# A change to a kernel

A Trainium2 kernel in Tile for eight cores. Each change is traced through the code before it is run; then its result is given, and at the end why.

## The inputs

From the reference program:

~~~python
kernel_name = 'mk_macaron_d1_jaxref_r8_1d2403'
_drawn_inputs = setup_float32
def setup_float32(seed: int=0):
    np.random.seed(seed)
    _w = jnp.asarray
    def _L0_attn_setup():
        import jax, jax.numpy as jnp
        import numpy as np
        FP32_EPS = 1.1920929e-07
        def rms_norm(x):
            return x * jax.lax.rsqrt(jnp.mean(x * x, axis=-1, keepdims=True) + FP32_EPS)
        key = jax.random.key(0)
        k1, k2, k3, k4 = jax.random.split(key, 4)
        n_embd, n_qkv = (128, 128)
        B, T = (4, 1024)
        def casted_init(k, out_f, in_f):
            s = 3.0 ** 0.5 * in_f ** (-0.5)
            return jax.random.uniform(k, (out_f, in_f), jnp.float32, -s, s)
        return {'x': jax.random.normal(k1, (B, T, n_embd), jnp.float32), 'w_qkv': casted_init(k2, 3 * n_qkv, n_embd), 'w_swiglu': casted_init(k3, 2 * n_embd, n_qkv), 'w_out': casted_init(k4, n_embd, n_embd)}
    _L0_attn_in = _L0_attn_setup()
    def _L0_ffn_setup():
        import jax, jax.numpy as jnp
        import numpy as np
        B, S, D, F, E, NS, K = (2, 128, 128, 512, 8, 8, 2)
        FS = F // NS
        key = jax.random.key(0)
        ks = jax.random.split(key, 8)
        scale = 0.02
        return {'hidden_states': jax.random.normal(ks[0], (B, S, D), jnp.float32), 'gate_W': jax.random.normal(ks[1], (E, D), jnp.float32) * scale, 'w1_e': jax.random.normal(ks[2], (E, D, F), jnp.float32) * scale, 'w3_e': jax.random.normal(ks[3], (E, D, F), jnp.float32) * scale, 'w2_e': jax.random.normal(ks[4], (E, F, D), jnp.float32) * scale, 'w1_s': jax.random.normal(ks[5], (NS, D, FS), jnp.float32) * scale, 'w3_s': jax.random.normal(ks[6], (NS, D, FS), jnp.float32) * scale, 'w2_s': jax.random.normal(ks[7], (NS, FS, D), jnp.float32) * scale}
    _L0_ffn_in = _L0_ffn_setup()
    _d = {'L0_attn_x': _L0_attn_in['x'], 'L0_attn_w_qkv': _L0_attn_in['w_qkv'], 'L0_attn_w_swiglu': _L0_attn_in['w_swiglu'], 'L0_attn_w_out': _L0_attn_in['w_out'], 'L0_ffn_gate_W': _L0_ffn_in['gate_W'], 'L0_ffn_w1_e': _L0_ffn_in['w1_e'], 'L0_ffn_w3_e': _L0_ffn_in['w3_e'], 'L0_ffn_w2_e': _L0_ffn_in['w2_e'], 'L0_ffn_w1_s': _L0_ffn_in['w1_s'], 'L0_ffn_w3_s': _L0_ffn_in['w3_s'], 'L0_ffn_w2_s': _L0_ffn_in['w2_s']}
    _x0 = _d['L0_attn_x']
    _d['L0_attn_x'] = jax.random.normal(jax.random.fold_in(jax.random.key(0), 1), (16, 256, 128), dtype=_x0.dtype)
    del _x0
    return _d
def setup_float32(seed=0):
    import zlib
    import numpy as np
    out = dict(_drawn_inputs(seed))
    spreads = {}
    factors = {'L0_attn_w_qkv': 5.879,
     'L0_attn_w_swiglu': 5.195,
     'L0_attn_w_out': 5.105,
     'L0_ffn_gate_W': 8.0,
     'L0_ffn_w1_e': 8.0,
     'L0_ffn_w3_e': 8.0,
     'L0_ffn_w2_e': 8.0,
     'L0_ffn_w1_s': 8.0,
     'L0_ffn_w3_s': 8.0,
     'L0_ffn_w2_s': 8.0}
    for name, (base, spread) in spreads.items():
        noise = np.random.default_rng([zlib.crc32(name.encode()), seed]).standard_normal(out[name].shape)
        drawn = base * np.exp(spread * noise) if base else spread * noise
        out[name] = jnp.asarray(drawn.astype(out[name].dtype))
    for name, factor in factors.items():
        out[name] = (out[name] * factor).astype(out[name].dtype)
    return out
def setup_inputs():
    return {k: jnp.asarray(v).astype(jnp.bfloat16) for k, v in setup_float32(0).items()}
~~~

## The kernel

This version passes the check below. Lines that stand in the diff are not repeated here, as marked.

~~~python
import math
from concourse import mybir
F32 = mybir.dt.float32
BF16 = mybir.dt.bfloat16
ACT = mybir.ActivationFunctionType
ALU = mybir.AluOpType
# ... lines 7 to 12 stand in the diff
    nc = tc.nc
    x_in = ins["L0_attn_x"]
# ... lines 15 to 26 stand in the diff
        nc.sync.dma_start(out=xb[:, 0:1], in_=xv[:, 0:1])
        gw_r = cp.tile([8, 128], BF16, name="gw_r")
        nc.sync.dma_start(out=gw_r[:], in_=ins["L0_ffn_gate_W"][:, :])
        w1s = cp.tile([128, 8, 64], BF16, name="w1s")
        w3s = cp.tile([128, 8, 64], BF16, name="w3s")
        w2s = cp.tile([128, 4, 128], BF16, name="w2s")
        nc.sync.dma_start(out=w1s[:], in_=ins["L0_ffn_w1_s"].rearrange("n d f -> d n f"))
        nc.sync.dma_start(out=w3s[:], in_=ins["L0_ffn_w3_s"].rearrange("n d f -> d n f"))
        nc.sync.dma_start(out=xb[:, 1:4], in_=xv[:, 1:4])
        nc.sync.dma_start(out=w2s[:], in_=ins["L0_ffn_w2_s"].rearrange("n f d -> (n f) d").rearrange("(p c) d -> p c d", c=4))
        w1g, w3g, w2g = {}, {}, {}
        wdram = (ins["L0_ffn_w1_e"], ins["L0_ffn_w3_e"], ins["L0_ffn_w2_e"])
        watt_r = cp.tile([128, 6, 128], BF16, name="watt_r")
        for e in range(8):
            t1 = cp.tile([128, 512], BF16, name=f"w1_{e}")
            t3 = cp.tile([128, 512], BF16, name=f"w3_{e}")
            t2 = cp.tile([128, 4, 128], BF16, name=f"w2_{e}")
            nc.sync.dma_start(out=t1[:], in_=wdram[0][e])
            nc.sync.dma_start(out=t3[:], in_=wdram[1][e])
            nc.sync.dma_start(out=t2[:], in_=wdram[2][e].rearrange("(p c) d -> p c d", c=4))
            w1g[e], w3g[e], w2g[e] = t1, t3, t2
        nc.sync.dma_start(out=watt_r[:, 0:3], in_=ins["L0_attn_w_qkv"].rearrange("(c p) d -> p c d", p=128))
        nc.sync.dma_start(out=watt_r[:, 3:5], in_=ins["L0_attn_w_swiglu"].rearrange("(c p) d -> p c d", p=128))
        nc.sync.dma_start(out=watt_r[:, 5], in_=ins["L0_attn_w_out"][:, :])
        ident = cp.tile([128, 128], BF16, name="ident")
        triu = cp.tile([128, 128], BF16, name="triu")
        ones = cp.tile([128, 128], BF16, name="ones")
        nc.vector.memset(ones[:], 1.0)
        nc.gpsimd.affine_select(out=ident[:], in_=ones[:], pattern=[[-1, 128]], compare_op=ALU.is_equal, fill=0.0, base=0, channel_multiplier=1)
        negh = cp.tile([128, 2], F32, name="negh")
        nc.vector.memset(negh[:], -0.5)
        neg1 = cp.tile([128, 8], F32, name="neg1")
        nc.vector.memset(neg1[:], -1.0)
        qkeps = cp.tile([128, 2], F32, name="qkeps")
        nc.vector.memset(qkeps[:, 0:1], 4.0 * EPS2)
        nc.vector.memset(qkeps[:, 1:2], 16.0 * EPS2)
        nc.gpsimd.affine_select(out=triu[:], in_=ones[:], pattern=[[1, 128]], compare_op=ALU.is_ge, fill=0.0, base=0, channel_multiplier=-1)
        gw_ps = pm.tile([128, 8], BF16, name="m")
        nc.tensor.transpose(gw_ps[:], gw_r[:], ident[:8, :8])
# ... lines 66 to 267 stand in the diff
~~~

## The check

Each version is built for the chip and then run in the instruction-level simulator with its race detector on. The run must end, and the outputs must be finite and agree with the reference within bounds. A version can fail by a data race, a semaphore race, a deadlock, NaN or inf, wrong values, a read of memory that it has not written, or a refusal by the build. The simulator fills memory that was never written with NaN and refuses most reads of bytes that still belong to an earlier tile. Tile gives a tile its slot at its first write; tiles of one tag take their slots in the order in which the code first writes them, while other ready work may be reordered; a deadlock over slots is found when the kernel is built.

## Change 1, to the kernel above

~~~diff
--- before.py
+++ after.py
@@ -7,6 +7,69 @@
 EPS = 1e-5
 EPS2 = 1.1920929e-07
 NCH = 4
+NB = {"h": 2, "u": 2, "acc": 1, "m": 3}
+OFF = (3, 6)
+PE, AC, DV, PL = "PE", "Activation", "DVE", "Pool"
+SEND = {PE: 0.21, AC: 0.17, DV: 0.18, PL: 0.10, "DMA": 0.0}
+class Op:
+    __slots__ = ("eng", "dur", "fn", "deps", "prio", "alloc", "frees", "end", "pending", "ready", "users", "at")
+class Sched:
+    def __init__(self):
+        self.ops = []
+    def add(self, eng, dur, fn, deps=(), prio=0.0, alloc=None, frees=(), at=0.0):
+        op = Op()
+        op.eng, op.dur, op.fn, op.prio = eng, dur, fn, (prio, len(self.ops))
+        op.deps = [d for d in deps if d is not None]
+        op.alloc, op.frees, op.end, op.users, op.at = alloc, list(frees), None, [], at
+        op.ready = at
+        op.pending = len(op.deps)
+        for d in op.deps:
+            d.users.append(op)
+        self.ops.append(op)
+        return op
+    def run(self):
+        free = {k: [0.0] * n for k, n in NB.items()}
+        clock = {PE: 0.0, AC: 0.0, DV: 0.0, PL: 0.0}
+        pool = {e: [o for o in self.ops if o.eng == e and o.pending == 0] for e in clock}
+        order = []
+        left = len(self.ops)
+        while left:
+            best = None
+            for e, ops in pool.items():
+                t = clock[e]
+                for o in ops:
+                    s = max(t, o.ready)
+                    if o.alloc:
+                        if not free[o.alloc]:
+                            continue
+                        s = max(s, min(free[o.alloc]))
+                    key = (s, o.prio)
+                    if best is None or key < best[0]:
+                        best = (key, o, s)
+            assert best is not None, "no operation can start"
+            _, o, s = best
+            pool[o.eng].remove(o)
+            o.end = s + o.dur
+            clock[o.eng] = o.end
+            if o.alloc:
+                free[o.alloc].remove(min(free[o.alloc]))
+            for k in o.frees:
+                free[k].append(o.end + SEND[o.eng])
+            for u in o.users:
+                lag = SEND[o.eng] if (o.eng != PE or u.eng != PE) else 0.0
+                if o.eng == u.eng and o.eng in (AC, DV):
+                    lag = 0.13
+                if u.eng == PL and o.eng != PL:
+                    lag += 0.05
+                u.ready = max(u.ready, o.end + lag)
+                u.pending -= 1
+                if u.pending == 0:
+                    pool[u.eng].append(u)
+            order.append((s, len(order), o))
+            left -= 1
+        for _, _, o in order:
+            o.fn()
+        return max(clock.values())
 def input_shard_spec():
     return {"L0_attn_x": (("core_a", "core_b", "hbm"), None, None)}
 def kernel(tc, ins, outs):
@@ -15,12 +78,12 @@
     out = outs[0]
     with (
         tc.sbuf_pool(name="const", bufs=1) as cp,
-        tc.sbuf_pool(name="work", bufs=4) as wp,
-        tc.sbuf_pool(name="hot", bufs=4) as hp,
-        tc.psum_pool(name="psh", bufs=2) as ph,
-        tc.psum_pool(name="psu", bufs=3) as pu,
-        tc.psum_pool(name="psa", bufs=1) as pa,
-        tc.psum_pool(name="psm", bufs=2) as pm,
+        tc.sbuf_pool(name="work", bufs=8) as wp,
+        tc.sbuf_pool(name="hot", bufs=6) as hp,
+        tc.psum_pool(name="psh", bufs=NB["h"]) as ph,
+        tc.psum_pool(name="psu", bufs=NB["u"]) as pu,
+        tc.psum_pool(name="psa", bufs=NB["acc"]) as pa,
+        tc.psum_pool(name="psm", bufs=NB["m"]) as pm,
     ):
         xb = cp.tile([128, NCH, 128], BF16, name="xb")
         xv = x_in.rearrange("s (j p) d -> p (s j) d", p=128)
@@ -66,202 +129,313 @@
         gwT = cp.tile([128, 8], BF16, name="gwT")
         nc.vector.tensor_copy(gwT[:], gw_ps[:])
         nc.vector.tensor_scalar(out=w2s[:], in0=w2s[:], scalar1=0.03125, scalar2=None, op0=ALU.mult)
-        def stats(x, extra):
-            st = wp.tile([128, 6], F32, name="st")
-            mv = wp.tile([128, 2], F32, name="mv")
-            nc.vector.bn_stats(st[:], x)
-            nc.vector.bn_aggr(mv[:], st[:])
+        S = Sched()
+        T = {}
+        def tl(pool, shape, dt, name):
+            return pool.tile(shape, dt, name=name)
+        def vop(eng, dur, key, pool, shape, dt, emit, deps, prio, tag=None, **kw):
+            def fn():
+                if key is not None:
+                    T[key] = pool.tile(shape, dt, name=tag or key)
+                emit()
+            return S.add(eng, dur, fn, deps, prio, **kw)
+        def stats(k, x, extra, prio, deps):
             n = 2 if extra else 1
-            ve = wp.tile([128, 2], F32, name="ve")
-            nc.vector.tensor_scalar(out=ve[:, 0:1], in0=mv[:, 1:2], scalar1=EPS, scalar2=None, op0=ALU.add)
-            if extra:
-                nc.vector.tensor_scalar(out=ve[:, 1:2], in0=mv[:, 1:2], scalar1=1.0 + EPS2, scalar2=EPS2 * EPS, op0=ALU.mult, op1=ALU.add)
-            rs = wp.tile([128, 2], F32, name="rs")
-            nc.gpsimd.tensor_tensor(out=rs[:, 0:n], in0=ve[:, 0:n], in1=negh[:, 0:n], op=ALU.pow)
-            return mv, rs
-        def transposed(src, name, pool):
-            ps = pm.tile([128, 128], BF16, name="m")
-            nc.tensor.transpose(ps[:], src, ident[:])
-            sb = pool.tile([128, 128], BF16, name=name)
-            nc.scalar.copy(out=sb[:], in_=ps[:])
-            return sb
-        def prep(x, tag):
-            mv, rs = stats(x, False)
-            xn = wp.tile([128, 128], BF16, name="xn")
-            nc.vector.tensor_scalar(out=xn[:], in0=x, scalar1=mv[:, 0:1], scalar2=rs[:, 0:1], op0=ALU.subtract, op1=ALU.mult)
-            xnT = transposed(xn[:], f"xnT{tag}", cp)
-            lg = pm.tile([128, 8], F32, name="m")
-            nc.tensor.matmul(lg[:], lhsT=xnT[:], rhs=gwT[:], start=True, stop=True)
-            mx = wp.tile([128, 8], F32, name="mx")
-            nc.vector.max(out=mx[:], in_=lg[:])
-            z = wp.tile([128, 8], F32, name="z")
-            nc.vector.tensor_scalar(out=z[:], in0=lg[:], scalar1=mx[:, 0:1], scalar2=-0.5, op0=ALU.subtract, op1=ALU.mult)
-            t = wp.tile([128, 8], F32, name="t")
-            nc.scalar.activation(out=t[:], in_=z[:], func=ACT.Tanh)
-            a = wp.tile([128, 8], F32, name="a")
-            nc.vector.tensor_scalar(out=a[:], in0=t[:], scalar1=1.0, scalar2=None, op0=ALU.add)
-            r = wp.tile([128, 8], F32, name="r")
-            nc.vector.reciprocal(r[:], a[:])
-            ex = wp.tile([128, 8], F32, name="ex")
-            sm = wp.tile([128, 1], F32, name="sm")
-            nc.vector.scalar_tensor_tensor(out=ex[:], in0=r[:], scalar=2.0, in1=neg1[:], op0=ALU.mult, op1=ALU.add, accum_out=sm[:])
-            rsm = wp.tile([128, 1], F32, name="rsm")
-            nc.vector.reciprocal(rsm[:], sm[:])
-            g0 = wp.tile([128, 8], F32, name="g0")
-            nc.vector.scalar_tensor_tensor(out=g0[:], in0=lg[:], scalar=mx[:, 1:2], in1=ex[:], op0=ALU.is_ge, op1=ALU.mult)
-            gt = wp.tile([128, 8], BF16, name="gt")
-            nc.vector.tensor_scalar(out=gt[:], in0=g0[:], scalar1=rsm[:, 0:1], scalar2=0.25, op0=ALU.mult, op1=ALU.mult)
-            xg = cp.tile([128, 8, 128], BF16, name=f"xg{tag}")
+            def f1():
+                T[k + "st"] = wp.tile([128, 6], F32, name="st")
+                nc.vector.bn_stats(T[k + "st"][:], x())
+            o1 = S.add(DV, 0.202, f1, deps, prio)
+            def f2():
+                T[k + "mv"] = wp.tile([128, 2], F32, name="mv")
+                nc.vector.bn_aggr(T[k + "mv"][:], T[k + "st"][:])
+            o2 = S.add(DV, 0.075, f2, [o1], prio)
+            def f3():
+                mv = T[k + "mv"]
+                ve = T[k + "ve"] = wp.tile([128, 2], F32, name="ve")
+                nc.vector.tensor_scalar(out=ve[:, 0:1], in0=mv[:, 1:2], scalar1=EPS, scalar2=None, op0=ALU.add)
+                if extra:
+                    nc.vector.tensor_scalar(out=ve[:, 1:2], in0=mv[:, 1:2], scalar1=1.0 + EPS2, scalar2=EPS2 * EPS, op0=ALU.mult, op1=ALU.add)
+            o3 = S.add(DV, 0.07 * n, f3, [o2], prio)
+            def f4():
+                rs = T[k + "rs"] = wp.tile([128, 2], F32, name="rs")
+                nc.gpsimd.tensor_tensor(out=rs[:, 0:n], in0=T[k + "ve"][:, 0:n], in1=negh[:, 0:n], op=ALU.pow)
+            return S.add(PL, 0.345 + 0.16 * n, f4, [o3], prio)
+        def transposed(k, src, prio, deps):
+            def f1():
+                T[k + "ps"] = pm.tile([128, 128], BF16, name="m")
+                nc.tensor.transpose(T[k + "ps"][:], src(), ident[:])
+            o1 = S.add(PE, 0.066, f1, deps, prio, alloc="m")
+            def f2():
+                T[k] = cp.tile([128, 128], BF16, name=k)
+                nc.scalar.copy(out=T[k][:], in_=T[k + "ps"][:])
+            return S.add(AC, 0.158, f2, [o1], prio, frees=["m"])
+        def prep(k, x, prio, deps):
+            o = stats(k, x, False, prio, deps)
+            def f():
+                T[k + "xn"] = wp.tile([128, 128], BF16, name="xn")
+                nc.vector.tensor_scalar(out=T[k + "xn"][:], in0=x(), scalar1=T[k + "mv"][:, 0:1], scalar2=T[k + "rs"][:, 0:1], op0=ALU.subtract, op1=ALU.mult)
+            oxn = S.add(DV, 0.256, f, [o], prio)
+            oT = transposed(k + "xnT", lambda: T[k + "xn"][:], prio, [oxn])
+            def f():
+                T[k + "lg"] = pm.tile([128, 8], F32, name="m")
+                nc.tensor.matmul(T[k + "lg"][:], lhsT=T[k + "xnT"][:], rhs=gwT[:], start=True, stop=True)
+            o = S.add(PE, 0.03, f, [oT], prio, alloc="m")
+            def f():
+                lg = T[k + "lg"]
+                mx = T[k + "mx"] = wp.tile([128, 8], F32, name="mx")
+                nc.vector.max(out=mx[:], in_=lg[:])
+                z = T[k + "z"] = wp.tile([128, 8], F32, name="z")
+                nc.vector.tensor_scalar(out=z[:], in0=lg[:], scalar1=mx[:, 0:1], scalar2=-0.5, op0=ALU.subtract, op1=ALU.mult)
+                mk = T[k + "mk"] = wp.tile([128, 8], F32, name="mk")
+                nc.vector.tensor_scalar(out=mk[:], in0=lg[:], scalar1=mx[:, 1:2], scalar2=0.25, op0=ALU.is_ge, op1=ALU.mult)
+            o = S.add(DV, 0.5, f, [o], prio, frees=["m"])
+            def f():
+                t = T[k + "t"] = wp.tile([128, 8], F32, name="t")
+                nc.scalar.activation(out=t[:], in_=T[k + "z"][:], func=ACT.Tanh)
+            o = S.add(AC, 0.1, f, [o], prio)
+            def f():
+                a = wp.tile([128, 8], F32, name="a")
+                nc.vector.tensor_scalar(out=a[:], in0=T[k + "t"][:], scalar1=1.0, scalar2=None, op0=ALU.add)
+                r = wp.tile([128, 8], F32, name="r")
+                nc.vector.reciprocal(r[:], a[:])
+                ex = wp.tile([128, 8], F32, name="ex")
+                sm = wp.tile([128, 1], F32, name="sm")
+                nc.vector.scalar_tensor_tensor(out=ex[:], in0=r[:], scalar=2.0, in1=neg1[:], op0=ALU.mult, op1=ALU.add, accum_out=sm[:])
+                rsm = wp.tile([128, 1], F32, name="rsm")
+                nc.vector.reciprocal(rsm[:], sm[:])
+                gt = T[k + "gt"] = wp.tile([128, 8], BF16, name="gt")
+                nc.vector.scalar_tensor_tensor(out=gt[:], in0=ex[:], scalar=rsm[:, 0:1], in1=T[k + "mk"][:], op0=ALU.mult, op1=ALU.mult)
+            o = S.add(DV, 1.0, f, [o], prio)
+            xo_ = []
             for eg in range(2):
-                dg = wp.tile([128, 4, 128], BF16, name="dg")
-                nc.gpsimd.tensor_tensor(
-                    out=dg[:],
-                    in0=ident[:].unsqueeze(1).broadcast_to([128, 4, 128]),
-                    in1=gt[:, eg * 4:eg * 4 + 4].unsqueeze(2).broadcast_to([128, 4, 128]),
-                    op=ALU.mult)
-                xg_ps = pm.tile([128, 4, 128], F32, name="m")
-                nc.tensor.matmul(xg_ps[:], lhsT=xn[:], rhs=dg[:], start=True, stop=True)
-                nc.scalar.copy(out=xg[:, eg * 4:eg * 4 + 4], in_=xg_ps[:])
-            return xnT, xg
+                def f(eg=eg):
+                    if eg == 0:
+                        T[k + "xg"] = cp.tile([128, 8, 128], BF16, name=k + "xg")
+                    dg = T[k + f"dg{eg}"] = wp.tile([128, 4, 128], BF16, name="dg")
+                    nc.gpsimd.tensor_tensor(
+                        out=dg[:],
+                        in0=ident[:].unsqueeze(1).broadcast_to([128, 4, 128]),
+                        in1=T[k + "gt"][:, eg * 4:eg * 4 + 4].unsqueeze(2).broadcast_to([128, 4, 128]),
+                        op=ALU.mult)
+                o1 = S.add(PL, 0.995, f, [o], prio)
+                def f(eg=eg):
+                    ps = T[k + f"xgp{eg}"] = pm.tile([128, 4, 128], F32, name="m")
+                    nc.tensor.matmul(ps[:], lhsT=T[k + "xn"][:], rhs=T[k + f"dg{eg}"][:], start=True, stop=True)
+                o2 = S.add(PE, 0.263, f, [o1], prio, alloc="m")
+                def f(eg=eg):
+                    nc.scalar.copy(out=T[k + "xg"][:, eg * 4:eg * 4 + 4], in_=T[k + f"xgp{eg}"][:])
+                xo_.append(S.add(AC, 0.478, f, [o2], prio, frees=["m"]))
+            return oT, xo_
         w1sf = w1s[:].rearrange("p n f -> p (n f)")
         w3sf = w3s[:].rearrange("p n f -> p (n f)")
-        class Stream:
-            pend = []
-        def second(item):
-            g, w2, acc, first, last, fin = item
-            for c in range(4):
-                nc.tensor.matmul(acc[:], lhsT=g[:, c], rhs=w2[:, c], start=first and c == 0, stop=last and c == 3)
-            if fin is not None:
-                fin(acc)
-        def ffn(xnT, xg, fin):
-            acc = None
-            for e in [-1] + list(range(8)):
+        st = {"step": 0, "prevS": None}
+        def ffn(k, oT, oxg, wat):
+            ostart = None
+            for b in range(9):
+                e = b - 1
+                p = 1000.0 + st["step"]
+                st["step"] += 1
                 if e < 0:
-                    w1, w3, w2, mv3 = w1sf, w3sf, w2s, xnT[:]
+                    w1, w3, w2 = w1sf, w3sf, w2s
                 else:
-                    w1, w3, w2, mv3 = w1g[e][:], w3g[e][:], w2g[e], xg[:, e]
+                    w1, w3, w2 = w1g[e][:], w3g[e][:], w2g[e]
                 w1 = w1.rearrange("p (q c) -> p c q", c=4)
                 w3 = w3.rearrange("p (q c) -> p c q", c=4)
-                h = ph.tile([128, 4, 128], F32, name="h")
-                u = pu.tile([128, 4, 128], F32, name="u")
-                for c in range(4):
-                    nc.tensor.matmul(h[:, c], lhsT=w1[:, c], rhs=xnT[:], start=True, stop=True)
-                for c in range(4):
-                    nc.tensor.matmul(u[:, c], lhsT=w3[:, c], rhs=mv3, start=True, stop=True)
-                sg = hp.tile([128, 4, 128], BF16, name="sg")
-                nc.scalar.activation(out=sg[:], in_=h[:], func=ACT.Silu)
-                g = hp.tile([128, 4, 128], BF16, name="g")
-                nc.vector.tensor_tensor(out=g[:], in0=sg[:], in1=u[:], op=ALU.mult)
-                Stream.pend.append([g, w2, acc, e < 0, e == 7, fin if e == 7 else None])
-                if len(Stream.pend) > 2:
-                    it = Stream.pend[0]
-                    if it[3]:
-                        it[2] = pa.tile([128, 128], F32, name="acc")
-                        Stream.acc = it[2]
-                    it[2] = Stream.acc
-                    second(Stream.pend.pop(0))
-        def flush():
-            while Stream.pend:
-                it = Stream.pend.pop(0)
-                it[2] = Stream.acc
-                second(it)
+                kk = f"{k}_{b}"
+                at = wat[b]
+                def f(kk=kk, w1=w1):
+                    h = T[kk + "h"] = ph.tile([128, 4, 128], F32, name="h")
+                    for c in range(4):
+                        nc.tensor.matmul(h[:, c], lhsT=w1[:, c], rhs=T[k + "xnT"][:], start=True, stop=True)
+                oh = S.add(PE, 0.263, f, [oT], p, alloc="h", at=at)
+                def f(kk=kk, w3=w3, e=e):
+                    u = T[kk + "u"] = pu.tile([128, 4, 128], F32, name="u")
+                    mv3 = T[k + "xnT"][:] if e < 0 else T[k + "xg"][:, e]
+                    for c in range(4):
+                        nc.tensor.matmul(u[:, c], lhsT=w3[:, c], rhs=mv3, start=True, stop=True)
+                ou = S.add(PE, 0.263, f, [oT, oh, None if e < 0 else oxg[e // 4]], p, alloc="u", at=at + 0.4)
+                def f(kk=kk):
+                    sg = T[kk + "sg"] = hp.tile([128, 4, 128], BF16, name="sg")
+                    nc.scalar.activation(out=sg[:], in_=T[kk + "h"][:], func=ACT.Silu)
+                osg = S.add(AC, 0.478, f, [oh], p, frees=["h"])
+                if b in OFF:
+                    def f(kk=kk):
+                        uc = T[kk + "uc"] = hp.tile([128, 4, 128], BF16, name="uc")
+                        nc.scalar.copy(out=uc[:], in_=T[kk + "u"][:])
+                    ouc = S.add(AC, 0.478, f, [ou], p, frees=["u"])
+                    def f(kk=kk):
+                        g = T[kk + "g"] = hp.tile([128, 4, 128], BF16, name="g")
+                        nc.gpsimd.tensor_tensor(out=g[:], in0=T[kk + "sg"][:], in1=T[kk + "uc"][:], op=ALU.mult)
+                    og = S.add(PL, 0.98, f, [osg, ouc], p)
+                else:
+                    def f(kk=kk):
+                        g = T[kk + "g"] = hp.tile([128, 4, 128], BF16, name="g")
+                        nc.vector.tensor_tensor(out=g[:], in0=T[kk + "sg"][:], in1=T[kk + "u"][:], op=ALU.mult)
+                    og = S.add(DV, 0.602, f, [osg, ou], p, frees=["u"])
+                def f(kk=kk, w2=w2, b=b):
+                    if b == 0:
+                        T[k + "acc"] = pa.tile([128, 128], F32, name="acc")
+                    for c in range(4):
+                        nc.tensor.matmul(T[k + "acc"][:], lhsT=T[kk + "g"][:, c], rhs=w2[:, c], start=b == 0 and c == 0, stop=b == 8 and c == 3)
+                st["prevS"] = S.add(PE, 0.263, f, [og, st["prevS"]], p, alloc="acc" if b == 0 else None, at=at + 0.8)
+            return st["prevS"]
         watt = cp.tile([128, 6, 128], BF16, name="watt")
-        def load_watt():
-            wps = pm.tile([128, 6, 128], BF16, name="m")
-            for i in range(6):
-                nc.tensor.transpose(wps[:, i], watt_r[:, i], ident[:])
-            nc.vector.tensor_copy(watt[:], wps[:])
+        def load_watt(at):
+            def f():
+                wps = T["wps"] = pm.tile([128, 6, 128], BF16, name="m")
+                for i in range(6):
+                    nc.tensor.transpose(wps[:, i], watt_r[:, i], ident[:])
+            o = S.add(PE, 0.4, f, [], 50.0, alloc="m", at=at)
+            def f():
+                nc.scalar.copy(out=watt[:], in_=T["wps"][:])
+            return S.add(AC, 0.7, f, [o], 50.0, frees=["m"])
         wqkvT = watt[:, 0:3].rearrange("p a b -> p (a b)")
-        wkvs = {}
-        def attn(x1, ch):
-            mv, rs = stats(x1, True)
-            hr = wp.tile([128, 128], BF16, name="hr")
-            nc.vector.tensor_scalar(out=hr[:], in0=x1, scalar1=mv[:, 0:1], scalar2=rs[:, 1:2], op0=ALU.subtract, op1=ALU.mult)
-            r1 = wp.tile([128, 1], F32, name="r1")
-            nc.gpsimd.tensor_scalar(out=r1[:], in0=rs[:, 0:1], scalar1=1.0, scalar2=None, op0=ALU.add)
-            mr = wp.tile([128, 1], F32, name="mr")
-            nc.gpsimd.tensor_tensor(out=mr[:], in0=mv[:, 0:1], in1=rs[:, 0:1], op=ALU.mult)
-            xl = wp.tile([128, 128], F32, name="xl")
-            nc.gpsimd.tensor_scalar(out=xl[:], in0=x1, scalar1=r1[:, 0:1], scalar2=mr[:, 0:1], op0=ALU.mult, op1=ALU.subtract)
-            hrT = transposed(hr[:], "hrT", wp)
-            ss = wp.tile([128, 2], F32, name="ss")
-            junk = wp.tile([128, 128], BF16, name="junk")
-            qkv = pm.tile([128, 3, 128], F32, name="m")
-            nc.tensor.matmul(qkv[:], lhsT=hrT[:], rhs=wqkvT, start=True, stop=True)
-            for i in range(2):
-                nc.scalar.activation(out=junk[:], in_=qkv[:, i], func=ACT.Square, scale=(2.0, 4.0)[i] / math.sqrt(128.0), accum_out=ss[:, i:i + 1])
-            se = wp.tile([128, 2], F32, name="se")
-            nc.vector.tensor_tensor(out=se[:], in0=ss[:], in1=qkeps[:], op=ALU.add)
-            rr = wp.tile([128, 2], F32, name="rr")
-            nc.gpsimd.tensor_tensor(out=rr[:], in0=se[:], in1=negh[:], op=ALU.pow)
-            tq = wp.tile([128, 128], F32, name="tq")
-            tk = wp.tile([128, 128], F32, name="tk")
-            nc.scalar.activation(out=tk[:], in_=qkv[:, 1], func=ACT.Tanh, scale=rr[:, 1:2])
-            nc.scalar.activation(out=tq[:], in_=qkv[:, 0], func=ACT.Tanh, scale=rr[:, 0:1])
-            a = wp.tile([128, 128], F32, name="ea")
-            nc.vector.tensor_scalar(out=a[:], in0=tk[:], scalar1=-1.0, scalar2=1.0, op0=ALU.mult, op1=ALU.add)
-            r = wp.tile([128, 128], F32, name="er")
-            nc.vector.reciprocal(r[:], a[:])
-            s = wp.tile([128, 128], F32, name="es")
-            nc.vector.scalar_tensor_tensor(out=s[:], in0=tk[:], scalar=1.0, in1=r[:], op0=ALU.add, op1=ALU.mult)
-            wkv = cp.tile([128, 2, 128], BF16, name=f"wkv{ch}")
-            nc.vector.tensor_tensor(out=wkv[:, 0], in0=s[:], in1=s[:], op=ALU.mult)
-            nc.vector.tensor_tensor(out=wkv[:, 1], in0=wkv[:, 0], in1=qkv[:, 2], op=ALU.mult)
-            wkvs[ch] = wkv
-            c_ps = pm.tile([128, 2, 128], F32, name="m")
-            if ch % 2:
-                nc.tensor.matmul(c_ps[:], lhsT=ones[:], rhs=wkvs[ch - 1][:], start=True, stop=False)
-            nc.tensor.matmul(c_ps[:], lhsT=triu[:], rhs=wkv[:], start=ch % 2 == 0, stop=True)
-            d = wp.tile([128, 128], F32, name="d")
-            nc.vector.tensor_scalar(out=d[:], in0=c_ps[:, 0], scalar1=1e-6, scalar2=None, op0=ALU.add)
-            rd = wp.tile([128, 128], F32, name="rd")
-            nc.vector.reciprocal(rd[:], d[:])
-            zz = wp.tile([128, 128], F32, name="zz")
-            nc.vector.scalar_tensor_tensor(out=zz[:], in0=tq[:], scalar=1.0, in1=rd[:], op0=ALU.add, op1=ALU.mult)
-            y = wp.tile([128, 128], BF16, name="y")
-            nc.vector.scalar_tensor_tensor(out=y[:], in0=zz[:], scalar=0.5, in1=c_ps[:, 1], op0=ALU.mult, op1=ALU.mult)
-            yT = transposed(y[:], "yT", wp)
-            uv = pm.tile([128, 2, 128], F32, name="m")
-            for i in range(2):
-                nc.tensor.matmul(uv[:, i], lhsT=watt[:, 3 + i], rhs=yT[:], start=True, stop=True)
-            sg = wp.tile([128, 128], BF16, name="sgA")
-            nc.scalar.activation(out=sg[:], in_=uv[:, 1], func=ACT.Silu)
-            p = wp.tile([128, 128], BF16, name="pA")
-            nc.vector.tensor_tensor(out=p[:], in0=sg[:], in1=uv[:, 0], op=ALU.mult)
-            o_ps = pm.tile([128, 128], F32, name="m")
-            nc.tensor.matmul(o_ps[:], lhsT=p[:], rhs=watt[:, 5], start=True, stop=True)
-            x2 = cp.tile([128, 128], F32, name=f"x2_{ch}")
-            nc.vector.tensor_tensor(out=x2[:], in0=xl[:], in1=o_ps[:], op=ALU.add)
-            return x2
-        x2s, pr, pr2 = {}, {}, {}
+        owkv = {}
+        def attn(k, ch, prio, ox1, ow):
+            x1 = lambda: T[k + "x1"][:]
+            o = stats(k + "A", x1, True, prio, [ox1])
+            def f():
+                hr = T[k + "hr"] = wp.tile([128, 128], BF16, name="hr")
+                nc.vector.tensor_scalar(out=hr[:], in0=x1(), scalar1=T[k + "Amv"][:, 0:1], scalar2=T[k + "Ars"][:, 1:2], op0=ALU.subtract, op1=ALU.mult)
+            ohr = S.add(DV, 0.256, f, [o], prio)
+            def f():
+                rs, mv = T[k + "Ars"], T[k + "Amv"]
+                r1 = wp.tile([128, 1], F32, name="r1")
+                nc.gpsimd.tensor_scalar(out=r1[:], in0=rs[:, 0:1], scalar1=1.0, scalar2=None, op0=ALU.add)
+                mr = wp.tile([128, 1], F32, name="mr")
+                nc.gpsimd.tensor_tensor(out=mr[:], in0=mv[:, 0:1], in1=rs[:, 0:1], op=ALU.mult)
+                xl = T[k + "xl"] = wp.tile([128, 128], F32, name="xl")
+                nc.gpsimd.tensor_scalar(out=xl[:], in0=x1(), scalar1=r1[:, 0:1], scalar2=mr[:, 0:1], op0=ALU.mult, op1=ALU.subtract)
+            oxl = S.add(PL, 1.2, f, [o], prio + 0.9)
+            ohT = transposed(k + "hrT", lambda: T[k + "hr"][:], prio, [ohr])
+            def f():
+                q = T[k + "qkv"] = pm.tile([128, 3, 128], F32, name="m")
+                nc.tensor.matmul(q[:], lhsT=T[k + "hrT"][:], rhs=wqkvT, start=True, stop=True)
+            oq = S.add(PE, 0.2, f, [ohT, ow], prio, alloc="m")
+            def f():
+                ss = T[k + "ss"] = wp.tile([128, 2], F32, name="ss")
+                junk = wp.tile([128, 128], BF16, name="junk")
+                for i in range(2):
+                    nc.scalar.activation(out=junk[:], in_=T[k + "qkv"][:, i], func=ACT.Square, scale=(2.0, 4.0)[i] / math.sqrt(128.0), accum_out=ss[:, i:i + 1])
+            o = S.add(AC, 0.5, f, [oq], prio)
+            def f():
+                v = T[k + "v"] = wp.tile([128, 128], BF16, name="v")
+                nc.scalar.copy(out=v[:], in_=T[k + "qkv"][:, 2])
+            ov_ = S.add(AC, 0.158, f, [oq], prio + 0.5)
+            def f():
+                se = T[k + "se"] = wp.tile([128, 2], F32, name="se")
+                nc.vector.tensor_tensor(out=se[:], in0=T[k + "ss"][:], in1=qkeps[:], op=ALU.add)
+            o = S.add(DV, 0.073, f, [o], prio)
+            def f():
+                rr = T[k + "rr"] = wp.tile([128, 2], F32, name="rr")
+                nc.gpsimd.tensor_tensor(out=rr[:], in0=T[k + "se"][:], in1=negh[:], op=ALU.pow)
+            o = S.add(PL, 0.665, f, [o], prio)
+            def f():
+                tk = T[k + "tk"] = wp.tile([128, 128], F32, name="tk")
+                nc.scalar.activation(out=tk[:], in_=T[k + "qkv"][:, 1], func=ACT.Tanh, scale=T[k + "rr"][:, 1:2])
+            otk = S.add(AC, 0.251, f, [o], prio)
+            def f():
+                tq = T[k + "tq"] = wp.tile([128, 128], F32, name="tq")
+                nc.scalar.activation(out=tq[:], in_=T[k + "qkv"][:, 0], func=ACT.Tanh, scale=T[k + "rr"][:, 0:1])
+            otq = S.add(AC, 0.251, f, [o, ov_], prio, frees=["m"])
+            def f():
+                a = T[k + "ea"] = wp.tile([128, 128], F32, name="ea")
+                nc.vector.tensor_scalar(out=a[:], in0=T[k + "tk"][:], scalar1=-1.0, scalar2=1.0, op0=ALU.mult, op1=ALU.add)
+            o = S.add(DV, 0.135, f, [otk], prio)
+            def f():
+                r = T[k + "er"] = wp.tile([128, 128], F32, name="er")
+                nc.vector.reciprocal(r[:], T[k + "ea"][:])
+            o = S.add(DV, 0.869, f, [o], prio)
+            def f():
+                s = T[k + "es"] = wp.tile([128, 128], F32, name="es")
+                nc.vector.scalar_tensor_tensor(out=s[:], in0=T[k + "tk"][:], scalar=1.0, in1=T[k + "er"][:], op0=ALU.add, op1=ALU.mult)
+            o = S.add(DV, 0.202, f, [o], prio)
+            def f():
+                wkv = T[f"wkv{ch}"] = cp.tile([128, 2, 128], BF16, name=f"wkv{ch}")
+                s = T[k + "es"]
+                nc.vector.tensor_tensor(out=wkv[:, 0], in0=s[:], in1=s[:], op=ALU.mult)
+            o = S.add(DV, 0.202, f, [o], prio)
+            def f():
+                wkv = T[f"wkv{ch}"]
+                nc.vector.tensor_tensor(out=wkv[:, 1], in0=wkv[:, 0], in1=T[k + "v"][:], op=ALU.mult)
+            o = S.add(DV, 0.14, f, [o, ov_], prio)
+            owkv[ch] = o
+            def f():
+                c_ps = T[k + "c"] = pm.tile([128, 2, 128], F32, name="m")
+                if ch % 2:
+                    nc.tensor.matmul(c_ps[:], lhsT=ones[:], rhs=T[f"wkv{ch - 1}"][:], start=True, stop=False)
+                nc.tensor.matmul(c_ps[:], lhsT=triu[:], rhs=T[f"wkv{ch}"][:], start=ch % 2 == 0, stop=True)
+            oc = S.add(PE, 0.262 if ch % 2 else 0.131, f, [o, owkv[ch - 1] if ch % 2 else None], prio, alloc="m")
+            def f():
+                d = T[k + "d"] = wp.tile([128, 128], F32, name="d")
+                nc.vector.tensor_scalar(out=d[:], in0=T[k + "c"][:, 0], scalar1=1e-6, scalar2=None, op0=ALU.add)
+            o = S.add(DV, 0.198, f, [oc], prio)
+            def f():
+                rd = T[k + "rd"] = wp.tile([128, 128], F32, name="rd")
+                nc.vector.reciprocal(rd[:], T[k + "d"][:])
+            o = S.add(DV, 0.869, f, [o], prio)
+            def f():
+                zz = T[k + "zz"] = wp.tile([128, 128], F32, name="zz")
+                nc.vector.scalar_tensor_tensor(out=zz[:], in0=T[k + "tq"][:], scalar=1.0, in1=T[k + "rd"][:], op0=ALU.add, op1=ALU.mult)
+            o = S.add(DV, 0.202, f, [o, otq], prio)
+            def f():
+                y = T[k + "y"] = wp.tile([128, 128], BF16, name="y")
+                nc.vector.scalar_tensor_tensor(out=y[:], in0=T[k + "zz"][:], scalar=0.5, in1=T[k + "c"][:, 1], op0=ALU.mult, op1=ALU.mult)
+            o = S.add(DV, 0.202, f, [o], prio, frees=["m"])
+            o = transposed(k + "yT", lambda: T[k + "y"][:], prio, [o])
+            def f():
+                uv = T[k + "uv"] = pm.tile([128, 2, 128], F32, name="m")
+                for i in (1, 0):
+                    nc.tensor.matmul(uv[:, i], lhsT=watt[:, 3 + i], rhs=T[k + "yT"][:], start=True, stop=True)
+            ouv = S.add(PE, 0.131, f, [o], prio, alloc="m")
+            def f():
+                sg = T[k + "sgA"] = wp.tile([128, 128], BF16, name="sgA")
+                nc.scalar.activation(out=sg[:], in_=T[k + "uv"][:, 1], func=ACT.Silu)
+            o = S.add(AC, 0.158, f, [ouv], prio)
+            def f():
+                p = T[k + "pA"] = wp.tile([128, 128], BF16, name="pA")
+                nc.vector.tensor_tensor(out=p[:], in0=T[k + "sgA"][:], in1=T[k + "uv"][:, 0], op=ALU.mult)
+            o = S.add(DV, 0.202, f, [o], prio, frees=["m"])
+            def f():
+                ps = T[k + "o"] = pm.tile([128, 128], F32, name="m")
+                nc.tensor.matmul(ps[:], lhsT=T[k + "pA"][:], rhs=watt[:, 5], start=True, stop=True)
+            o = S.add(PE, 0.066, f, [o], prio, alloc="m")
+            def f():
+                x2 = T[k + "x2"] = cp.tile([128, 128], F32, name=k + "x2")
+                nc.vector.tensor_tensor(out=x2[:], in0=T[k + "xl"][:], in1=T[k + "o"][:], op=ALU.add)
+            return S.add(DV, 0.202, f, [o, oxl], prio, frees=["m"])
+        LOAD0 = 2.9
+        wat1 = [LOAD0 + 1.3] + [LOAD0 + 1.6 + 1.13 * (e + 1) for e in range(8)]
+        wat0 = [0.0] * 9
+        pr, o2 = {}, {}
         for ch in range(NCH):
-            pr[ch] = prep(xb[:, ch], f"a{ch}")
-        load_watt()
-        def fin1(ch):
-            def f(acc):
-                x1 = wp.tile([128, 128], F32, name="x1")
-                nc.vector.tensor_tensor(out=x1[:], in0=xb[:, ch], in1=acc[:], op=ALU.add)
-                x2s[ch] = attn(x1[:], ch)
-                pr2[ch] = prep(x2s[ch][:], f"b{ch}")
-            return f
+            pr[ch] = prep(f"a{ch}", lambda ch=ch: xb[:, ch], float(ch) if ch == 0 else 100.0 + ch, [S.add(DV, 0.01, lambda: None, [], 0.0, at=2.0 if ch == 0 else 4.0)])
+        ow = load_watt(LOAD0 + 11.5)
         for ch in range(NCH):
-            ffn(*pr[ch], fin1(ch))
-        flush()
+            oS = ffn(f"a{ch}", *pr[ch], wat1)
+            k = f"c{ch}"
+            def f(ch=ch, k=k):
+                x1 = T[k + "x1"] = wp.tile([128, 128], F32, name="x1")
+                nc.vector.tensor_tensor(out=x1[:], in0=xb[:, ch], in1=T[f"a{ch}acc"][:], op=ALU.add)
+            ox1 = S.add(DV, 0.202, f, [oS], 10.0, frees=["acc"])
+            ox2 = attn(k, ch, 20.0 + ch, ox1, ow)
+            o2[ch] = (ox2, prep(f"b{ch}", lambda k=k: T[k + "x2"][:], 20.0 + ch, [ox2]))
         xo = cp.tile([128, NCH, 128], BF16, name="xo")
-        every = [cp.tile([128, 8, 256], BF16, name=f"ev{s}") for s in range(2)]
-        def fin2(ch):
-            def f(acc):
-                nc.vector.tensor_tensor(out=xo[:, ch], in0=x2s[ch][:], in1=acc[:], op=ALU.add)
-            return f
+        every = [cp.tile([128, 8, 128], BF16, name=f"ev{s}") for s in range(NCH)]
+        incs = []
+        ov = out.rearrange("(r s) (j p) d -> s j p r d", s=2, j=2)
         for ch in range(NCH):
-            ffn(*pr2[ch], fin2(ch))
-        flush()
-        with tc.collective(replica_groups=[list(range(8))], shared_outs=[every[0][:], every[1][:]], sems=2) as cc:
-            for s in range(2):
-                cc.remote_dma_broadcast_einops(every[s][:], xo[:, 2 * s:2 * s + 2].rearrange("p j d -> p (j d)"), remote_sem=cc.sems[s], repeat="R p f -> S p R f")
-            for s in range(2):
-                cc.wait_inc(cc.sems[s], 16, acquire=[every[s][:]])
-        ov = out.rearrange("(r s) (j p) d -> s j p r d", s=2, j=2)
-        for s in range(2):
-            for j in range(2):
-                nc.sync.dma_start(out=ov[s, j], in_=every[s][:, :, j * 128:(j + 1) * 128])
+            oS = ffn(f"b{ch}", *o2[ch][1], wat0)
+            def f(ch=ch):
+                nc.vector.tensor_tensor(out=xo[:, ch], in0=T[f"c{ch}x2"][:], in1=T[f"b{ch}acc"][:], op=ALU.add)
+            oxo = S.add(DV, 0.202, f, [oS], 10.0, frees=["acc"])
+            def f(ch=ch):
+                cc = T["cc"]
+                cc.remote_dma_broadcast_einops(every[ch][:], xo[:, ch], remote_sem=cc.sems[ch], repeat="R p f -> S p R f")
+                cc.wait_inc(cc.sems[ch], 16, acquire=[every[ch][:]])
+                nc.sync.dma_start(out=ov[ch // 2, ch % 2], in_=every[ch][:])
+            S.add(PL, 0.1, f, [oxo], 10.0)
+        with tc.collective(replica_groups=[list(range(8))], shared_outs=[e[:] for e in every], sems=NCH) as cc:
+            T["cc"] = cc
+            with tc.manual_schedule(engines={mybir.EngineType.PE, mybir.EngineType.Activation, mybir.EngineType.DVE, mybir.EngineType.Pool}):
+                print("estimated", S.run())
~~~

### Trace

1. The diff, in order.
   - `NB`, `OFF`, `SEND`, `Op` and `Sched` form a Python list scheduler that picks an emission order.
   - Pools: work 4→8, hot 4→6. PSUM h/u/acc/m go from 2/3/1/2 to 2/2/1/3.
   - `stats`, `transposed`, `prep`, `ffn`, `load_watt` and `attn` become closures in `S`. The gate mask `mk` replaces `g0`.
   - For b = 3 and 6, `u` goes through `uc` on ACT and a GpSimd multiply.
   - `every` becomes four [128, 8, 128] tiles with four semaphores. Broadcast, wait and output DMA run per chunk.
   - Everything is emitted inside `tc.manual_schedule(engines={PE, Activation, DVE, Pool})`.

2. PSUM space. Do the pools still fit? 2+2+1+3 = 8 banks. An h tile is 4·128·4 = 2048 bytes, and qkv takes 1536. Each tile fits one bank, and the Trainium skill's PSUM page gives eight banks. Closed.

3. Operand legality. Does GpSimd touch PSUM? The offloaded multiply reads `T[kk + "sg"]` and `T[kk + "uc"]`, both from `hp`. `uc` is written by `nc.scalar.copy(out=uc[:], in_=T[kk + "u"][:])`. `dg`, `xl`, `rs` and `rr` read SBUF only. Legal.

4. Arithmetic. `mk` = (lg ≥ second max)·0.25 and `gt` = ex·rsm·mk, the same product as before. `v` rounds qkv[:,2] to BF16 before a product that was BF16 anyway, a small change. uv runs as `for i in (1, 0)`, with disjoint columns and start and stop on each, so no open group loses its bits.

5. Names. Does any closure read a key that was never set? `T[k+"xnT"]` is written by the ACT copy before h through `oT`. `T[k+"xg"]` is created at eg 0; eg 1 has the same priority, a later index and the same ready time. `tk` and `tq` both read qkv, but only `tq` frees it in the model. They have equal ready and prio, except that `tq` also waits on `ov_`, so `tk` is first. Closed.

6. Collective. Each `cc.sems[ch]` has one broadcast and one wait of 16, as each of two semaphores had. `T["cc"]` is set before `S.run()`. xo[:, ch] has its DVE writer through `oxo`. No semaphore is shared between chunks.

7. Slots in `wp`. mv, st, ve and rs have 12 tiles over 8 slots; the first four are finished before c-chunk stats begin. dg has 16 over 8, each read soon by PE. Other tags have 4 or 8 tiles. No overcommit is visible.

8. Slots in `hp`. Is the run-ahead of sg bounded? `Sched` tracks only `NB = {"h", "u", "acc", "m"}`. sg, g and uc have 6 slots each and no `alloc`. h depends on `[oT]` alone; silu frees h at once; u for e ≥ 0 waits on `oxg[e // 4]`. So sg may be written many steps before the g that reads it.

9. First trips, using the durations of the code. a0: xnT is usable at about 4.62, h b0 runs 4.65–4.92, silu at 5.13. The gate chain gives dg0 at 7.23–8.22 and the xg0 copy on ACT at about 9.08. Silus emitted by then: a0b0, a0e0, a0e1, a1b0, a1e0. Then a0e2 at 9.56, a0e3 at 10.04 and a0e4 at about 11.1 to 11.2. Two g are emitted before a0e4's silu, a0b0's (8.01) being the first. At a0e4 six sg tiles are live against six slots.

10. Is that already a cycle? ACT's sg a0e4 gets its slot through a g already emitted ahead of it. The next sg, a1e1 at about 11.67, comes after a third g (11.21) and fits as well. So no cycle here.

11. Middle trips, while a1 to a3 run beside attn c0 to c2 and prep b0 to b2. Per chunk DVE has 7·0.602 ≈ 4.2 of g, about 4.4 of attention and 2.1 of prep, near 10.7. ACT has 9·0.478 + 2·0.478 plus about 3, near 8.3. PE has 9·0.789 = 7.1 plus small matmuls, near 8.6. Attention (20+ch) and x1 (10) outrank g (1000+). PE and ACT have spare time, and every xnT of a1 to a3 and every weight is there, so idle PE takes further h and idle ACT takes its silu.

12. How far does it go? Spare ACT time is about 2.4 per chunk, near five silus. Starting from roughly four live sg, the modelled count reaches about nine during a1 and more during a2. Six slots exist, so such an sg needs three or more later g.

13. Does one of those g stand behind work that needs ACT beyond the stalled sg? In attn, DVE's `ea` needs `tk` from ACT, `se` needs the two squares, `pA` needs `sgA`; the transposes feeding the matmuls need ACT copies. These outrank g, so DVE's fixed order has them between the g. With `tk` emitted after sg N on ACT and the g of all six live sg tiles held up behind `ea`: sg N waits on one of those g, which wait behind `ea`, which waits on `tk`, which waits behind sg N. The Trainium skill states strict FIFO for ScalarE and VectorE, and the manual schedule fixes the emission order, so nothing would break such a cycle. The exact N was not run out by hand.

14. g slots. S runs in one chain through `st["prevS"]`, so g of later steps stays live while a Pool multiply (0.98, behind dg and xl) is pending. Early on, a0e2's Pool g at about 16.3 is the fifth live tile, which fits. It is a second, weaker pressure on six slots.

15. Weighing. Legality, values, PSUM space and semaphores close. The riskiest new access is the sg write on ACT with six unmodelled slots under a fixed order. The early sg counts traced stay within six; the attention interval makes a closed wait likely, though not counted to the last tile. The forecast is a slot deadlock found at build, with a pass if run-ahead stays inside what DVE frees.

Verdict before the run: it deadlocks (chance of passing: 40 in 100).

### Result

The version deadlocked.

~~~text
concourse.bass_interp.DeadlockException: Deadlock detected!
Tile sg_1503 (needed by I-1504, InstActivation from kernel.py::259) is waiting for a slot of tag 'sg' (without tag= or offset=, a tile's tag is its name) of pool 'hot' (bufs=6); all of that tag's slots are held by sg_1361, sg_1380, sg_1421, sg_1458, sg_1472, sg_1490.
Tile h_1523 (needed by I-1524, InstMatmult from kernel.py::249) is waiting for a slot of tag 'h' (without tag= or offset=, a tile's tag is its name) of pool 'psh' (bufs=2); all of that tag's slots are held by h_1492, h_1505.
If the tiles on a line above must be live at the same time, raise bufs= for their tag or give some of them another tag.
Core 0, ins I-1522, InstActivation from kernel.py::259 deadlocked waiting for instruction I-1504, InstActivation from kernel.py::259 to start in instruction I-1522
Core 0, ins I-1525, InstMatmult from kernel.py::249 deadlocked waiting for instruction I-1524, InstMatmult from kernel.py::249 to start in instruction I-1525
Core 0, ins I-1526, InstMatmult from kernel.py::249 deadlocked waiting for instruction I-1524, InstMatmult from kernel.py::249 to start in instruction I-1526
Core 0, ins I-1529, InstTensorCopy from kernel.py::170 deadlocked waiting for instruction I-1522, InstActivation from kernel.py::259 to start in instruction I-1529
Core 0, ins I-1534, InstActivation from kernel.py::259 deadlocked waiting for instruction I-1527, InstMatmult from kernel.py::249 to complete in instruction I-1534
Core 0, ins I-1534, InstActivation from kernel.py::259 deadlocked waiting for instruction I-1524, InstMatmult 
~~~

## Trying a fix

Steps 8 and 13 found it. `sg_1503` waits for tag `sg` of pool `hot` (bufs=6), held by `sg_1361` to `sg_1490`; `h_1523` waits behind it. `NB` has no `sg`; this repair bounds steps in flight, covering `g` and `uc` too.

~~~diff
--- before.py
+++ after.py
@@ -229,5 +229,5 @@
         w1sf = w1s[:].rearrange("p n f -> p (n f)")
         w3sf = w3s[:].rearrange("p n f -> p (n f)")
-        st = {"step": 0, "prevS": None}
+        st = {"step": 0, "prevS": None, "S": []}
         def ffn(k, oT, oxg, wat):
             ostart = None
@@ -248,5 +248,5 @@
                     for c in range(4):
                         nc.tensor.matmul(h[:, c], lhsT=w1[:, c], rhs=T[k + "xnT"][:], start=True, stop=True)
-                oh = S.add(PE, 0.263, f, [oT], p, alloc="h", at=at)
+                oh = S.add(PE, 0.263, f, [oT, st["S"][-6] if len(st["S"]) >= 6 else None], p, alloc="h", at=at)
                 def f(kk=kk, w3=w3, e=e):
                     u = T[kk + "u"] = pu.tile([128, 4, 128], F32, name="u")
@@ -279,4 +279,5 @@
                         nc.tensor.matmul(T[k + "acc"][:], lhsT=T[kk + "g"][:, c], rhs=w2[:, c], start=b == 0 and c == 0, stop=b == 8 and c == 3)
                 st["prevS"] = S.add(PE, 0.263, f, [og, st["prevS"]], p, alloc="acc" if b == 0 else None, at=at + 0.8)
+                st["S"].append(st["prevS"])
             return st["prevS"]
         watt = cp.tile([128, 6, 128], BF16, name="watt")
~~~

The h of step n now follows the second matmuls of step n-6. Those run in step order, so at most six steps hold `sg`, `g` or `uc`, and every slot wait points backward in the emitted order. The next step in the chain never waits on a later one, so the scheduler still finishes. In `wp`, chunk dependencies keep `dg` within eight live tiles and the statistics within four. The per-chunk broadcasts have not yet run and are the remaining risk. Chance of passing: 86 in 100.

The patched version passed the check.

The run confirms that the build and the check pass, but not on a chip. The patch cures the fault, and gives up `h` run-ahead beyond six steps. `sg` alone would need less: its slot is free after `g`. The bounds in the forecast were reasoned, not measured. "The next step in the chain never waits on a later one" is too strong: it can wait for an `h` or `u` slot that a later step holds, but that step can proceed. `Sched` still counts no `wp` slots.

## Why change 1 failed

The rule comes from the code and the message: when the order of the engines is fixed, that order must fit the slots of every pool tag, modelled or not. `hp` has a limit that the list scheduler never saw.

The old kernel had only four slots per tag there. It had no manual order, and its code wrote each `g` right after its `sg`, so no silu of a later step came between them in the order of first writes.

On a chip. The build stops while the instructions are being ordered, so no program exists and nothing reaches a chip.

The trace in hindsight. Steps 8, 12 and 13 decided it: uncounted `sg` slots, silu run-ahead, and a cycle through fixed engine orders. The result settles the doubt left in 13 and 15. Step 13's link through `ea` and `tk` stays a guess, as the printed message does not name the return edge. It does show the ACT stall also holding both `h` slots and PE, which the trace did not include. Steps 9 to 12 rest on hand-simulated times that no run shows.

Step 14's pressure on `g` was not what the message reports, but the patched version bounds it as well. Step 1's "Everything is emitted inside `tc.manual_schedule`" is too wide: only the operations that `S.run()` emits are inside it. The input DMAs, the memsets, the transpose into `gw_ps` and the scaling of `w2s` are emitted before it. This does not touch the cause.

To carry over. When a change fixes the order of several engines from a hand-written schedule model, check that the model counts or bounds the slots of every pool tag, SBUF ones too. A producer that frees its modelled PSUM slot early can run past an unmodelled SBUF tag and close a cycle.
